# Schedule of the LSTM gate pre-activation fills across the steps of a block, and removal of two semaphores

A Trainium2 kernel in raw Bass, reviewed for correctness before it was run.

## The reference

~~~python
import numpy as np
import jax
import jax.numpy as jnp
def _softmax(x, axis=-1):
    return jax.nn.softmax(x, axis=axis)
def _gelu(x):
    return jax.nn.gelu(x, approximate=True)
def _silu(x):
    return jax.nn.silu(x)
def _sigmoid(x):
    return jax.nn.sigmoid(x)
def _layernorm(x, axis=-1, eps=1e-05):
    m = jnp.mean(x, axis=axis, keepdims=True)
    v = jnp.var(x, axis=axis, keepdims=True)
    return (x - m) / jnp.sqrt(v + eps)
def _scatter_add(tgt, idx, src, axis=0):
    return tgt.at[idx].add(src)
def _segment_sum(src, seg, n):
    return jax.ops.segment_sum(src, seg, n)
kernel_name = 'mk_adaln_attn_ffn_d1_seqx_r8_4520e3'
def setup_inputs(seed: int=0):
    np.random.seed(seed)
    _w = jnp.asarray
    def _rec_inputs():
        import jax
        import jax.numpy as jnp
        _rk = jax.random.key(seed)
        x = -0.000125 + 0.9999 * jax.random.normal(jax.random.fold_in(_rk, 1), (16, 128, 128), jnp.float32)
        _lenS = 128 - jax.random.randint(jax.random.fold_in(_rk, 7), (16,), 0, max(1, 128 // 4) + 1, jnp.int32)
        _lenS2 = 128 - jax.random.randint(jax.random.fold_in(_rk, 8), (16,), 0, max(1, 128 // 4) + 1, jnp.int32)
        cond_1024 = 0.00513981 + 1.0024 * jax.random.normal(jax.random.fold_in(_rk, 11), (16, 128), jnp.float32)
        return (x, cond_1024)
    x, cond_1024 = _rec_inputs()
    def _L0_cond_setup():
        import jax, jax.numpy as jnp
        import numpy as np
        IN_FEATURES = 128
        OUT_FEATURES = 128
        BATCH = 32
        SEQ = 128
        EPS = 1e-08
        key = jax.random.key(seed)
        k1, k2, k3 = jax.random.split(key, 3)
        Efou = jax.random.normal(k1, (BATCH, SEQ, IN_FEATURES), dtype=jnp.float32)
        y = jax.random.normal(k2, (BATCH, IN_FEATURES), dtype=jnp.float32)
        weight = jax.random.normal(k3, (IN_FEATURES, OUT_FEATURES), dtype=jnp.float32)
        return {'Efou': Efou, 'y': y, 'weight': weight}
    _L0_cond_all = _L0_cond_setup()
    _L0_cond_in = {k: v for k, v in _L0_cond_all.items() if k in ('weight',)}
    del _L0_cond_all
    def _L0_attn_setup():
        import jax, jax.numpy as jnp
        import numpy as np
        GROUP_SIZE = 64
        NUM_HEADS = 16
        NUM_KV_HEADS = 4
        ROPE_BASE = 10000.0
        def rms_norm(x):
            eps = jnp.asarray(jnp.finfo(x.dtype).eps, x.dtype)
            return x * jax.lax.rsqrt(jnp.mean(x * x, axis=-1, keepdims=True) + eps)
        def ternary_weight(w, g=GROUP_SIZE):
            wb = w.astype(jnp.bfloat16)
            wg = wb.reshape(-1, g)
            scale = jnp.clip(jnp.mean(jnp.abs(wg), axis=-1, keepdims=True), 1e-08)
            q = jnp.clip(jnp.round(wg / scale), -1, 1)
            wq = (q * scale).reshape(w.shape)
            return wb + jax.lax.stop_gradient(wq - wb)
        def ternary_linear(x, w):
            wt = ternary_weight(w).astype(x.dtype)
            return x @ wt.T
        def apply_rotary_emb(x, cos, sin):
            half = x.shape[-1] // 2
            x1, x2 = (x[..., :half], x[..., half:])
            return jnp.concatenate((x1 * cos + x2 * sin, x1 * -sin + x2 * cos), axis=-1)
        def rotary_tables(seq_len, head_dim, dtype):
            inv_freq = 1.0 / ROPE_BASE ** (jnp.arange(0, head_dim, 2, dtype=jnp.float32) / head_dim)
            freqs = jnp.outer(jnp.arange(seq_len, dtype=jnp.float32), inv_freq)
            cos = jnp.cos(freqs)[None, :, None, :].astype(dtype)
            sin = jnp.sin(freqs)[None, :, None, :].astype(dtype)
            return (cos, sin)
        key = jax.random.key(seed)
        k1, k2, k3 = jax.random.split(key, 3)
        dim = 128
        q_size = NUM_HEADS * (dim // NUM_HEADS)
        kv_size = NUM_KV_HEADS * (dim // NUM_HEADS)
        return {'x': jax.random.normal(k1, (2, 256, dim), dtype=jnp.float32), 'w_qkv': jax.random.normal(k2, (q_size + 2 * kv_size, dim), dtype=jnp.float32) * 0.02, 'w_proj': jax.random.normal(k3, (dim, dim), dtype=jnp.float32) * 0.02, 'q_gain': jnp.ones((NUM_HEADS,), dtype=jnp.float32)}
    _L0_attn_all = _L0_attn_setup()
    _L0_attn_in = {k: v for k, v in _L0_attn_all.items() if k in ('w_qkv', 'w_proj', 'q_gain')}
    del _L0_attn_all
    def _L0_cond2_setup():
        import jax, jax.numpy as jnp
        import numpy as np
        import math
        D = 128
        H = 128
        key = jax.random.key(seed)
        k1, k2, k3, k4 = jax.random.split(key, 4)
        x = jax.random.normal(k1, (64, 64, D), dtype=jnp.float32)
        h0 = jax.random.normal(k2, (64, H), dtype=jnp.float32)
        Wx = jax.random.normal(k3, (D, 4 * H), dtype=jnp.float32) / math.sqrt(D)
        Wh = jax.random.normal(k4, (H, 4 * H), dtype=jnp.float32) / math.sqrt(H)
        b = jnp.zeros((4 * H,), dtype=jnp.float32)
        return {'x': x, 'h0': h0, 'Wx': Wx, 'Wh': Wh, 'b': b}
    _L0_cond2_all = _L0_cond2_setup()
    _L0_cond2_in = {k: v for k, v in _L0_cond2_all.items() if k in ('Wx', 'Wh', 'b')}
    del _L0_cond2_all
    def _L0_ffn_setup():
        import jax, jax.numpy as jnp
        import numpy as np
        QMAX = 127.0
        def _ste_round(v):
            return v + jax.lax.stop_gradient(jnp.round(v) - v)
        def _act_fake_quant(x, clip_factor):
            scale = jax.nn.sigmoid(clip_factor) * jnp.max(jnp.abs(x)) / QMAX
            return jnp.clip(_ste_round(x / scale), -QMAX - 1.0, QMAX) * scale
        def _weight_fake_quant(w):
            scale = jnp.max(jnp.abs(w), axis=1, keepdims=True) / QMAX
            return jnp.clip(_ste_round(w / scale), -QMAX - 1.0, QMAX) * scale
        key = jax.random.key(seed)
        k1, k2, k3, k4 = jax.random.split(key, 4)
        B, S, H, I = (8, 1024, 128, 352)
        return {'x': jax.random.normal(k1, (B, S, H), dtype=jnp.float32), 'clip_x': jnp.full((1,), 4.0, dtype=jnp.float32), 'clip_down': jnp.full((1,), 4.0, dtype=jnp.float32), 'w_gate': jax.random.normal(k2, (I, H), dtype=jnp.float32) * 0.02, 'w_up': jax.random.normal(k3, (I, H), dtype=jnp.float32) * 0.02, 'w_down': jax.random.normal(k4, (H, I), dtype=jnp.float32) * 0.02}
    _L0_ffn_all = _L0_ffn_setup()
    _L0_ffn_in = {k: v for k, v in _L0_ffn_all.items() if k in ('clip_x', 'clip_down', 'w_gate', 'w_up', 'w_down')}
    del _L0_ffn_all
    return {'x': x, 'cond_1024': cond_1024, 'L0_cond_weight': _L0_cond_in['weight'], 'L0_attn_w_qkv': _L0_attn_in['w_qkv'], 'L0_attn_w_proj': _L0_attn_in['w_proj'], 'L0_attn_q_gain': _L0_attn_in['q_gain'], 'L0_cond2_Wx': _L0_cond2_in['Wx'], 'L0_cond2_Wh': _L0_cond2_in['Wh'], 'L0_cond2_b': _L0_cond2_in['b'], 'L0_ffn_clip_x': _L0_ffn_in['clip_x'], 'L0_ffn_clip_down': _L0_ffn_in['clip_down'], 'L0_ffn_w_gate': _L0_ffn_in['w_gate'], 'L0_ffn_w_up': _L0_ffn_in['w_up'], 'L0_ffn_w_down': _L0_ffn_in['w_down']}
def reference(x, cond_1024, L0_cond_weight, L0_attn_w_qkv, L0_attn_w_proj, L0_attn_q_gain, L0_cond2_Wx, L0_cond2_Wh, L0_cond2_b, L0_ffn_clip_x, L0_ffn_clip_down, L0_ffn_w_gate, L0_ffn_w_up, L0_ffn_w_down):
    import jax
    import jax.numpy as jnp
    def _L0_cond_ref(Efou, y, weight):
        import jax, jax.numpy as jnp
        import numpy as np
        IN_FEATURES = 128
        OUT_FEATURES = 128
        BATCH = 32
        SEQ = 128
        EPS = 1e-08
        scale = 1.0 / np.sqrt(np.float32(weight.shape[0]))
        ys = y * scale
        d = jax.lax.rsqrt(jnp.einsum('bi,io->bo', ys * ys, weight * weight) + EPS)
        out = jnp.einsum('bsi,io->bso', Efou * ys[:, None, :], weight) * d[:, None, :]
        return out
    def _L0_attn_ref(x, w_qkv, w_proj, q_gain):
        import jax, jax.numpy as jnp
        import numpy as np
        GROUP_SIZE = 64
        NUM_HEADS = 16
        NUM_KV_HEADS = 4
        ROPE_BASE = 10000.0
        def rms_norm(x):
            eps = jnp.asarray(jnp.finfo(x.dtype).eps, x.dtype)
            return x * jax.lax.rsqrt(jnp.mean(x * x, axis=-1, keepdims=True) + eps)
        def ternary_weight(w, g=GROUP_SIZE):
            wb = w.astype(jnp.bfloat16)
            wg = wb.reshape(-1, g)
            scale = jnp.clip(jnp.mean(jnp.abs(wg), axis=-1, keepdims=True), 1e-08)
            q = jnp.clip(jnp.round(wg / scale), -1, 1)
            wq = (q * scale).reshape(w.shape)
            return wb + jax.lax.stop_gradient(wq - wb)
        def ternary_linear(x, w):
            wt = ternary_weight(w).astype(x.dtype)
            return x @ wt.T
        def apply_rotary_emb(x, cos, sin):
            half = x.shape[-1] // 2
            x1, x2 = (x[..., :half], x[..., half:])
            return jnp.concatenate((x1 * cos + x2 * sin, x1 * -sin + x2 * cos), axis=-1)
        def rotary_tables(seq_len, head_dim, dtype):
            inv_freq = 1.0 / ROPE_BASE ** (jnp.arange(0, head_dim, 2, dtype=jnp.float32) / head_dim)
            freqs = jnp.outer(jnp.arange(seq_len, dtype=jnp.float32), inv_freq)
            cos = jnp.cos(freqs)[None, :, None, :].astype(dtype)
            sin = jnp.sin(freqs)[None, :, None, :].astype(dtype)
            return (cos, sin)
        bsz, seqlen, dim = x.shape
        head_dim = dim // NUM_HEADS
        q_size = NUM_HEADS * head_dim
        kv_size = NUM_KV_HEADS * head_dim
        qkv = ternary_linear(x, w_qkv)
        q = qkv[..., :q_size].reshape(bsz, seqlen, NUM_HEADS, head_dim)
        k = qkv[..., q_size:q_size + kv_size].reshape(bsz, seqlen, NUM_KV_HEADS, head_dim)
        v = qkv[..., q_size + kv_size:].reshape(bsz, seqlen, NUM_KV_HEADS, head_dim)
        q, k = (rms_norm(q), rms_norm(k))
        cos, sin = rotary_tables(seqlen, head_dim, q.dtype)
        q = apply_rotary_emb(q, cos, sin)
        k = apply_rotary_emb(k, cos, sin)
        q = q * q_gain.astype(q.dtype)[None, None, :, None]
        rep = NUM_HEADS // NUM_KV_HEADS
        kr = jnp.repeat(k, rep, axis=2)
        vr = jnp.repeat(v, rep, axis=2)
        scale = 1.0 / jnp.sqrt(jnp.asarray(head_dim, q.dtype))
        scores = jnp.einsum('bqhd,bkhd->bhqk', q, kr) * scale
        causal = jnp.tril(jnp.ones((seqlen, seqlen), dtype=bool))
        scores = jnp.where(causal[None, None], scores, jnp.asarray(-jnp.inf, scores.dtype))
        probs = jax.nn.softmax(scores, axis=-1)
        y = jnp.einsum('bhqk,bkhd->bqhd', probs, vr).reshape(bsz, seqlen, dim)
        return ternary_linear(rms_norm(y), w_proj)
    def _L0_cond2_ref(x, h0, Wx, Wh, b):
        import jax, jax.numpy as jnp
        import numpy as np
        import math
        D = 128
        H = 128
        Hdim = h0.shape[1]
        xW = jnp.einsum('ntd,dk->ntk', x, Wx) + b
        c0 = jnp.zeros_like(h0)
        def step(carry, xw_t):
            prev_h, prev_c = carry
            a = xw_t + prev_h @ Wh
            i = jax.nn.sigmoid(a[:, :Hdim])
            f = jax.nn.sigmoid(a[:, Hdim:2 * Hdim])
            o = jax.nn.sigmoid(a[:, 2 * Hdim:3 * Hdim])
            g = jnp.tanh(a[:, 3 * Hdim:])
            next_c = f * prev_c + i * g
            next_h = o * jnp.tanh(next_c)
            return ((next_h, next_c), next_h)
        xW_t = jnp.swapaxes(xW, 0, 1)
        _, hs = jax.lax.scan(step, (h0, c0), xW_t)
        hn = jnp.swapaxes(hs, 0, 1)
        return hn
    def _L0_ffn_ref(x, clip_x, clip_down, w_gate, w_up, w_down):
        import jax, jax.numpy as jnp
        import numpy as np
        QMAX = 127.0
        def _ste_round(v):
            return v + jax.lax.stop_gradient(jnp.round(v) - v)
        def _act_fake_quant(x, clip_factor):
            scale = jax.nn.sigmoid(clip_factor) * jnp.max(jnp.abs(x)) / QMAX
            return jnp.clip(_ste_round(x / scale), -QMAX - 1.0, QMAX) * scale
        def _weight_fake_quant(w):
            scale = jnp.max(jnp.abs(w), axis=1, keepdims=True) / QMAX
            return jnp.clip(_ste_round(w / scale), -QMAX - 1.0, QMAX) * scale
        xq = _act_fake_quant(x, clip_x[0])
        gate = jnp.einsum('bsh,ih->bsi', xq, _weight_fake_quant(w_gate))
        up = jnp.einsum('bsh,ih->bsi', xq, _weight_fake_quant(w_up))
        h = _act_fake_quant(jax.nn.silu(gate) * up, clip_down[0])
        return jnp.einsum('bsi,hi->bsh', h, _weight_fake_quant(w_down))
    x = x + _L0_attn_ref(_L0_cond_ref(x, cond_1024, L0_cond_weight), L0_attn_w_qkv, L0_attn_w_proj, L0_attn_q_gain)
    x = x + _L0_ffn_ref(_L0_cond2_ref(x, cond_1024, L0_cond2_Wx, L0_cond2_Wh, L0_cond2_b), L0_ffn_clip_x, L0_ffn_clip_down, L0_ffn_w_gate, L0_ffn_w_up, L0_ffn_w_down)
    return x
_drawn_inputs = setup_inputs
def setup_inputs(seed=0):
    import zlib
    import numpy as np
    out = dict(_drawn_inputs(seed))
    spreads = {'L0_attn_q_gain': (1.0, 0.6), 'L0_cond2_b': (0.0, 0.8)}
    factors = {'L0_cond2_Wx': 8.0,
     'L0_cond2_Wh': 8.0,
     'L0_ffn_w_gate': 8.0,
     'L0_ffn_w_up': 8.0,
     'L0_ffn_w_down': 8.0}
    for name, (base, spread) in spreads.items():
        noise = np.random.default_rng([zlib.crc32(name.encode()), seed]).standard_normal(out[name].shape)
        drawn = base * np.exp(spread * noise) if base else spread * noise
        out[name] = jnp.asarray(drawn.astype(out[name].dtype))
    for name, factor in factors.items():
        out[name] = (out[name] * factor).astype(out[name].dtype)
    return out
~~~

## The kernel before

This version passed the check below.

Parts that the change does not touch are left out, as marked.

~~~python
from contextlib import ExitStack
import numpy as np
import concourse.bass as bass
from concourse import mybir
ALU = mybir.AluOpType
ACT = mybir.ActivationFunctionType
AX = mybir.AxisListType
F32 = mybir.dt.float32
F16 = mybir.dt.float16
BF16 = mybir.dt.bfloat16
I32 = mybir.dt.int32
P = 128
ROPE_BASE = 10000.0
QMAX = 127.0
MAGIC = 1.5 * 2.0 ** 23
MASKED = -3.0e38
FP32_EPS = 2.0 ** -23
H_SCALE = 8192.0
GATE_ORDER_IFO = 3
def adaln_attention_lstm_ffn(nc, xT, condT, cond_w, w_qkv, w_proj, q_gain, Wx, Wh, b, clip_x,
                             clip_down, w_gate, w_up, w_down, rope, outT):
    D, B, S = xT.shape
    HEADS = q_gain.shape[0]
    HD = D // HEADS
    KV = (w_qkv.shape[0] - D) // (2 * HD)
    REP = HEADS // KV
    NQKV = w_qkv.shape[0]
    NQK = (HEADS + KV) * HD
    GROUP = 64
    GATES = Wx.shape[1] // P
    I = w_gate.shape[0]
    IC = -(-I // P)
    I_LAST = I - (IC - 1) * P
    STACK = 32
    assert D == P and S == P and HD == 8 and REP == 4 and KV == 4
    TOK = B * S
    QUAD = 4 * S
    NQUAD = TOK // QUAD
    BANK_STEPS = 512 // (GATES * B)
    ROWS = STACK
    BLOCKS = S // ROWS
    BODY = ROWS
    with ExitStack() as ctx:
        def sb(name, shape, dt):
            return ctx.enter_context(nc.sbuf_tensor(name, shape, dt))
        def sem(name):
            return ctx.enter_context(nc.semaphore(name))
        bank = [ctx.enter_context(nc.psum_tensor(f"bank{i}", [P, 512], F32)) for i in range(8)]
        xT_sb = sb("xT_sb", [P, B, S], F32)
        cond_sb = sb("cond_sb", [P, B], F32)
        condw_sb = sb("condw_sb", [P, D], F32)
        w_nat = sb("w_nat", [P, 3, D], F32)
        gain_sb = sb("gain_sb", [P, HEADS], F32)
        wx_sb = sb("wx_sb", [P, GATES * P], F32)
        wh_sb = sb("wh_sb", [P, GATES * P], F32)
        bias_sb = sb("bias_sb", [1, GATES * P], F32)
        clip_sb = sb("clip_sb", [P, 2], F32)
        ffn_nat = sb("ffn_nat", [P, 3, 3 * P], F32)
        rope_sb = sb("rope_sb", [P, 2, HD], F32)
        ident_f = sb("ident_f", [P, P], F32)
        ident_h = sb("ident_h", [P, P], F16)
        ident_b = sb("ident_b", [P, P], BF16)
        mask_rows = sb("mask_rows", [P, KV, ROWS], BF16)
        mask_cols = sb("mask_cols", [P, BLOCKS, HEADS, ROWS], BF16)
        fence = sb("fence", [P, 2], F32)
        ones_row = sb("ones_row", [1, P], F32)
        ones_3 = sb("ones_3", [3, BANK_STEPS * B], BF16)
        ysT = sb("ysT", [P, B], F32)
        ys_sq = sb("ys_sq", [P, B], F32)
        condw_sq = sb("condw_sq", [P, D], F32)
        demod = sb("demod", [P, B], F32)
        rs_tmp = sb("rs_tmp", [P, B * (HEADS + KV)], F32)
        rs_x = sb("rs_x", [P, B * (HEADS + KV)], F32)
        rms = sb("rms", [P, B * (HEADS + KV)], F32)
        mod_x = sb("mod_x", [P, B, S], F32)
        modT = sb("modT", [P, B, S], F32)
        qkv = sb("qkv", [P, B, NQKV], F32)
        sq_rot = sb("sq_rot", [P, 2 * B * NQK], F32)
        sq, rot = sq_rot[:, 0:B * NQK], sq_rot[:, B * NQK:2 * B * NQK]
        qT_all = sq_rot[:, 0:B * P * REP // 2].bitcast(F16).rearrange("p (k b q) -> p k b q", k=BLOCKS, b=B)
        q_stack = sb("q_stack", [P, B, REP, KV, STACK], F16)
        k_stack = sb("k_stack", [P, B, KV, STACK], F16)
        neg_max = sb("neg_max", [P, B, BLOCKS * KV], F32)
        m_stack = sb("m_stack", [P, 2, BLOCKS, KV, STACK], F16)
        qT = sb("qT", [P, 2, BLOCKS, REP, ROWS], F16)
        probs = sb("probs", [P, 2, HEADS * ROWS], F32)
        v_all = mod_x[:, :, :].rearrange("p b (g e) -> p b g e", g=KV)
        yT_sb = sb("yT_sb", [P, 2, REP, 4, ROWS], F32)
        recip = sb("recip", [P, 2, HEADS], F32)
        y_tok = sb("y_tok", [P, NQUAD, D], F32)
        y_sq = sb("y_sq", [P, NQUAD, D], F32)
        y_sum = sb("y_sum", [P, NQUAD], F32)
        rms_y = sb("rms_y", [P, 3, NQUAD], F32)
        yn_tok = sb("yn_tok", [P, NQUAD, D], F32)
        ynT = sb("ynT", [P, B * ROWS], F32)
        x1T = sb("x1T", [P, S, B], F32)
        tw = sb("tw", [P, 3, D], F32)
        twT = sb("twT", [P, 3, D], F32)
        tw_b = sb("tw_b", [P, 3, D], BF16)
        tw_q = sb("tw_q", [P, 3, D], F32)
        tw_r = sb("tw_r", [P, 3, D], BF16)
        tw_s = sb("tw_s", [P, 6], BF16)
        tw_i = sb("tw_i", [P, 6], F32)
        gain_n = sb("gain_n", [P, HEADS], F32)
        gain_max = sb("gain_max", [P, 4], F32)
        wh_hi = sb("wh_hi", [P, GATES * P], F16)
        wh_lo = sb("wh_lo", [P, GATES * P], F16)
        bias_r = sb("bias_r", [1, GATES * P], F32)
        bias_part = sb("bias_part", [1, 3, GATES * P], BF16)
        bias_3 = sb("bias_3", [3, GATES * P], BF16)
        h0_f = sb("h0_f", [P, B], F32)
        gates_sb = sb("gates_sb", [P, 2, (GATES + 1) * B], F32)
        prod = sb("prod", [P, 2 * B], F32)
        o_scaled = sb("o_scaled", [P, B], F32)
        tanh_c = sb("tanh_c", [P, B], F32)
        h_hi = sb("h_hi", [P, 2, B], F16)
        h_lo = sb("h_lo", [P, 2, B], F16)
        hidden = modT[:, :, :].rearrange("p b s -> p (b s)")
        wmax = sb("wmax", [P, 4], F32)
        wexp = sb("wexp", [P, 4], I32)
        fmax = sb("fmax", [P, 3, 3], F32)
        fscale = sb("fscale", [P, 3, 3], F32)
        finv = sb("finv", [P, 3, 3], F32)
        fq_f = sb("fq_f", [P, 3, 3 * P], F32)
        fq = sb("fq", [P, 3, 3 * P], BF16)
        fqT = sb("fqT", [P, 3, IC, P], BF16)
        sig = sb("sig", [P, 2], F32)
        amax = sb("amax", [P, 8], F32)
        xscale = sb("xscale", [P, 8], F32)
        gu_scale = sb("gu_scale", [P, 2, 3], F32)
        xq = sb("xq", [P, TOK], BF16)
        silu_g = sb("silu_g", [P, 2, QUAD], F32)
        h_ffn = sb("h_ffn", [P, IC, TOK], F32)
        h_max = sb("h_max", [P, NQUAD * IC], F32)
        hid_max = sb("hid_max", [P, S // BANK_STEPS], F32)
        kT_rows = h_ffn[:, 0:2, :].rearrange("p k t -> p (k t)").bitcast(F16).rearrange("p (b g k) -> p b g k", b=B, g=KV)
        silu_p = xT_sb[:, 0:8, :].rearrange("p (u b) s -> p u (b s)", u=2)
        up_p = xT_sb[:, 8:16, :].rearrange("p (u b) s -> p u (b s)", u=2)
        hq = q_stack[:, :, :, :, :].rearrange("p b j g e -> p (b j g e)")[:, 0:IC * TOK].bitcast(BF16).rearrange(
            "p (k t) -> p k t", k=IC)
        out_sb = sb("out_sb", [P, 2, QUAD], F32)
        H2 = HD // 2
        rot4 = rot.rearrange("p (b h e) -> p b h e", b=B, e=HD)
        sq4 = sq.rearrange("p (b h e) -> p b h e", b=B, e=HD)
        qk = qkv[:, :, 0:NQK].rearrange("p b (h e) -> p b h e", e=HD)
        qs = q_stack[:, :, :, :, :].rearrange("p b j g e -> p b (j g) e")
        factor = wexp[:, 3:4].bitcast(F32)
        ld_x = [sem(f"ld_x{i}") for i in range(NQUAD)]
        ld_cond = sem("ld_cond")
        ld_tern = sem("ld_tern")
        ld_small = sem("ld_small")
        ld_lstm = sem("ld_lstm")
        ld_ffn = sem("ld_ffn")
        consts = sem("consts")
        pads = sem("pads")
        dve = sem("dve")
        pool = sem("pool")
        act = sem("act")
        sq_ready = sem("sq_ready")
        demod_sum = sem("demod_sum")
        modx_ready = sem("modx_ready")
        lin_ready = sem("lin_ready")
        modT_ready = sem("modT_ready")
        tern_ready = sem("tern_ready")
        ternT_psum = sem("ternT_psum")
        ternT_ready = sem("ternT_ready")
        qkv_psum = sem("qkv_psum")
        qkv_even = sem("qkv_even")
        qkv_odd = sem("qkv_odd")
        turned_qk = sem("turned_qk")
        squares = sem("squares")
        squares_summed = sem("squares_summed")
        cos_ready = sem("cos_ready")
        sin_ready = sem("sin_ready")
        rotated = sem("rotated")
        hi_ready = sem("hi_ready")
        factor_ready = sem("factor_ready")
        scaled = sem("scaled")
        finv_ready = sem("finv_ready")
        stack_ready = sem("stack_ready")
        qkT_psum = sem("qkT_psum")
        qkT_ready = sem("qkT_ready")
        scores = sem("scores")
        maxed = sem("maxed")
        stacked = sem("stacked")
        max_hi = sem("max_hi")
        max_lo = sem("max_lo")
        qall_psum = sem("qall_psum")
        qall_ready = sem("qall_ready")
        demod_read = sem("demod_read")
        v_pads = sem("v_pads")
        probs_ready = sem("probs_ready")
        yT_ready = sem("yT_ready")
        turned = sem("turned")
        v_ready = sem("v_ready")
        scores2 = sem("scores2")
        pv_done = sem("pv_done")
        inverted = sem("inverted")
        y_ready = sem("y_ready")
        y_sq_ready = sem("y_sq_ready")
        y_squares = sem("y_squares")
        rsq = sem("rsq")
        rms_ready = sem("rms_ready")
        yn_ready = sem("yn_ready")
        ynT_psum = sem("ynT_psum")
        ynT_ready = sem("ynT_ready")
        proj_psum = sem("proj_psum")
        x1_ready = sem("x1_ready")
        lstm_w = sem("lstm_w")
        bias_split = sem("bias_split")
        bias_placed = sem("bias_placed")
        wmax_ready = sem("wmax_ready")
        wmax_all = sem("wmax_all")
        preact = sem("preact")
        gates_done = sem("gates_done")
        products = sem("products")
        cell = sem("cell")
        o_ready = sem("o_ready")
        tanh_done = sem("tanh_done")
        hidden_hi = sem("hidden_hi")
        hidden_f = sem("hidden_f")
        hidden_lo = sem("hidden_lo")
        hid_maxed = sem("hid_maxed")
        ffn_q = sem("ffn_q")
        fqT_psum = sem("fqT_psum")
        fqT_ready = sem("fqT_ready")
        exp_clip = sem("exp_clip")
        amax_part = sem("amax_part")
        amax_row = sem("amax_row")
        amax_one = sem("amax_one")
        amax_all = sem("amax_all")
        xscales = sem("xscales")
        xrounded = sem("xrounded")
        xclip = sem("xclip")
        hrounded = sem("hrounded")
        xq_ready = sem("xq_ready")
        gu_scales = sem("gu_scales")
        gateup = sem("gateup")
        silu_done = sem("silu_done")
        h_done = sem("h_done")
        hmaxed = sem("hmaxed")
        up_done = sem("up_done")
        h_pool = sem("h_pool")
        hclip = sem("hclip")
        hq_ready = sem("hq_ready")
        hq_dve = sem("hq_dve")
        down_psum = sem("down_psum")
        out_ready = sem("out_ready")
        stored = [sem(f"stored{i}") for i in range(NQUAD)]
        LIN_BANKS = (0, 1, 6, 7)
        CONSTS, PADS = 11, 8
        GATE_SCALES = ((slice(0, GATE_ORDER_IFO * P), 0.5), (slice(GATE_ORDER_IFO * P, GATES * P), 1.0))
        ORDER = (IC - 1,) + tuple(range(IC - 1))
        POOLED = IC - 1
        PIECES_H = [(0, slice(k, k + 1)) for k in range(IC)] + [(c, slice(0, IC)) for c in range(1, NQUAD - 1)] + [
            (NQUAD - 1, slice(k, k + 1)) for k in range(IC)]
        ON_DVE = IC
        block = ctx.enter_context(nc.Block())
        EXP_AT, PV_AT, YT_AT = 1, 1, 2
        TOK_AT = YT_AT + 3
        LAST_TOK_AT = TOK_AT + B - 4
        Y_AT = TOK_AT + 4
        RMS_AT = LAST_TOK_AT + 3
        TURN_AT = RMS_AT + 4
        YNT_AT, PROJ_AT = TURN_AT + 1, TURN_AT + 1
        RESIDUAL_AT = PROJ_AT + 2
        SLOTS = RESIDUAL_AT + 1
        RSQ = 11
        def head_rows(g):
            return slice(STACK * g, STACK * (g + 1))
        @block.sync
        def _(sp):
            sp.dma_start(cond_sb[:, :], condT).then_inc(ld_cond, 16)
            sp.dma_start(condw_sb[:, :], cond_w).then_inc(ld_cond, 16)
            for r in range(NQUAD):
                sp.dma_start(xT_sb[:, 4 * r:4 * r + 4, :], xT[:, 4 * r:4 * r + 4, :]).then_inc(ld_x[r], 16)
            sp.wait_ge(consts, 1)
            sp.dma_start(w_nat[:, 0, :], w_qkv[0:P, :]).then_inc(ld_tern, 16)
            sp.dma_start(w_nat[0:NQKV - P, 1, :], w_qkv[P:NQKV, :]).then_inc(ld_tern, 16)
            sp.dma_start(w_nat[:, 2, :], w_proj).then_inc(ld_tern, 16)
            sp.dma_start(rope_sb[:, :, :], rope).then_inc(ld_small, 16)
            sp.dma_start(gain_sb[:, :], q_gain.partition_broadcast(P)).then_inc(ld_small, 16)
            sp.dma_start(clip_sb[:, 0:1], clip_x.partition_broadcast(P)).then_inc(ld_small, 16)
            sp.dma_start(clip_sb[:, 1:2], clip_down.partition_broadcast(P)).then_inc(ld_small, 16)
            sp.dma_start(wh_sb[:, :], Wh).then_inc(ld_lstm, 16)
            sp.dma_start(wx_sb[:, :], Wx).then_inc(ld_lstm, 16)
            sp.dma_start(bias_sb[:, :], b.unsqueeze(0)).then_inc(ld_lstm, 16)
            sp.wait_ge(pads, 6)
            for m, w in enumerate((w_gate, w_up)):
                sp.dma_start(ffn_nat[:, m, 0:(IC - 1) * P].rearrange("p (c d) -> p c d", c=IC - 1),
                             w[0:(IC - 1) * P, :].rearrange("(c p) d -> p c d", p=P)).then_inc(ld_ffn, 16)
                sp.dma_start(ffn_nat[0:I_LAST, m, (IC - 1) * P:IC * P], w[(IC - 1) * P:I, :]).then_inc(ld_ffn, 16)
            sp.dma_start(ffn_nat[:, 2, 0:I], w_down).then_inc(ld_ffn, 16)
            sp.wait_ge(bias_split, 4)
            for part in range(3):
                sp.dma_start(bias_3[part:part + 1, :], bias_part[:, part, :]).then_inc(bias_placed, 16)
            for c in range(NQUAD):
                sp.wait_ge(out_ready, c + 1)
                sp.dma_start(outT[:, c * QUAD:(c + 1) * QUAD], out_sb[:, c % 2, :]).then_inc(stored[c], 16)
            for c in range(NQUAD):
                sp.wait_ge(stored[c], 16)
        @block.gpsimd
        def _(gp):
            nc.gpsimd.memset(w_nat[NQKV - P:P, 1, :], 0.0).then_inc(consts, 1)
            gp.wait_ge(consts, 1)
# ... lines 306 to 417 left out
        def _(ac):
# ... lines 419 to 495 left out
            def lstm_step(t, s):
                now, nxt = s % 2, (s + 1) % 2
                ac.wait_ge(preact, t + 1)
                slot = (s % BANK_STEPS) * GATES * B
                nc.scalar.activation(gates_sb[:, now, 0:GATES * B],
                                     bank[(s // BANK_STEPS) % 2][:, slot:slot + GATES * B], ACT.Tanh,
                                     scale=scale).then_inc(gates_done, 1)
                ac.wait_ge(cell, t + 1)
# ... lines 504 to 551 left out
        def _(pe):
# ... lines 553 to 602 left out
                                     start=(j == 0), stop=True, skip_group_check=True)
                for k in range(BLOCKS):
                    ins = nc.tensor.matmul(out[:, k, :, :], m_stack[:, c, k, :, :].rearrange("p g e -> p (g e)"),
                                           ident_h[:, :], start=False, stop=True, skip_group_check=True)
                ins.then_inc(qall_psum, 1)
            pe.wait_ge(stack_ready, 1)
            pe.wait_ge(demod_read, 1)
            transpose_stacks(0, 0, True)
            def max_pair(i, first, last, halves=1, second=False):
                for c in range(2):
                    bt = 2 * i + c
                    if halves == 2 and c == 1:
                        pe.wait_ge(stack_ready, 2)
                    if not (last and c == 1):
                        transpose_stacks(bt + 1, 1 - c, first and c == 0)
                    score_rows(bt, c, first and c == 0)
                    if not first:
                        query_stacks(bt - 2, c, second)
            max_pair(0, True, False)
            max_pair(1, False, False, second=True)
            with pe.Fori(2, B // 4 - 1) as i:
                max_pair(i, False, False)
            max_pair(B // 4 - 1, False, False, 2)
            with pe.Fori(B // 4, B // 2 - 1) as i:
                max_pair(i, False, False)
            max_pair(B // 2 - 1, False, True)
            for c in range(2):
                query_stacks(B - 2 + c, c, False)
            def score_cols(k, bt, c, first):
                n = k * B + bt
                if not first:
                    pe.wait_ge(probs_ready, n - 1)
                nc.tensor.matmul(bank[2 + c][:, :], ident_b[:, :],
                                 mask_cols[:, bass.ds(k, 1), :, :].rearrange("p k h q -> p (k h q)"), start=True, stop=True,
                                 skip_group_check=True)
                for g in range(KV):
                    ins = nc.tensor.matmul(bank[2 + c][:, g * P:(g + 1) * P], kT_rows[:, bt, g, :],
                                           qT_all[:, bass.ds(k, 1), bt, :].rearrange("p k q -> p (k q)"), start=False, stop=True,
                                           skip_group_check=True)
                ins.then_inc(scores2, 1)
            def weigh_values(k, bt, c, first):
                n = k * B + bt
                pe.wait_ge(probs_ready, n + 1)
                if not first:
                    pe.wait_ge(yT_ready, n - 1)
                    if bt == 1:
                        pe.wait_ge(ynT_ready, k)
                for g in range(KV):
                    ins = nc.tensor.matmul(bank[5 + 2 * c][head_rows(g), 0:P], v_all[:, bt, g, :],
                                           probs[:, c, g * P:(g + 1) * P], start=True, stop=True,
                                           tile_position=(0, STACK * g))
                ins.then_inc(pv_done, 1)
            def turn_quad(k, quad, heads, first):
                if heads[0] == 0:
                    pe.wait_ge(yT_ready, B * k + 4 * quad + 4)
                    if quad > 0 or not first:
                        pe.wait_ge(y_ready, NQUAD * k + quad)
                for j in heads:
                    ins = nc.tensor.transpose(bank[6][:, j * P:(j + 1) * P],
                                              yT_sb[:, quad % 2, j, :, :].rearrange("p b q -> p (b q)"), ident_f[:, :])
                    if j == REP - 1:
                        ins.then_inc(turned, 1)
            def turn_block(k):
                pe.wait_ge(yn_ready, k + 1)
                for quad in range(NQUAD):
                    ins = nc.tensor.transpose(bank[7][:, quad * P:(quad + 1) * P], yn_tok[:, quad, :], ident_f[:, :])
                ins.then_inc(ynT_psum, 1)
            def project(k, half, first):
                if half == 0:
                    pe.wait_ge(ynT_ready, k + 1)
                    if not first:
                        pe.wait_ge(x1_ready, k)
                cols = slice(half * B * ROWS // 2, (half + 1) * B * ROWS // 2)
                nc.tensor.matmul(bank[4][:, cols], twT[:, 2, :], ynT[:, cols], start=True, stop=True).then_inc(proj_psum, 1)
            def attend(k, s, first=False):
                if s < B:
                    score_cols(k, s, s % 2, first and s < 2)
                if PV_AT <= s < PV_AT + B:
                    bt = s - PV_AT
                    weigh_values(k, bt, bt % 2, first and bt < 2)
                if TOK_AT <= s < LAST_TOK_AT:
                    turn_quad(k, (s - TOK_AT) // 4, [(s - TOK_AT) % 4], first)
                if s == LAST_TOK_AT:
                    turn_quad(k, NQUAD - 1, range(REP), first)
                if s == TURN_AT:
                    turn_block(k)
                if PROJ_AT <= s < PROJ_AT + 2:
                    project(k, s - PROJ_AT, first)
            pe.wait_ge(qall_ready, B)
            pe.wait_ge(maxed, BLOCKS * B)
            pe.wait_ge(pads, PADS)
            pe.wait_ge(v_ready, 1)
            def fill_piece(dst, chunk, piece, done=False):
                g = piece % GATES
                out = bank[dst][:, :].rearrange("p (s g b) -> p s g b", g=GATES, b=B)[:, :, g, :]
                if piece < GATES:
                    nc.tensor.matmul(out, bias_3[:, g * P:(g + 1) * P], ones_3[:, :],
                                     start=(piece == 0), stop=False, skip_group_check=True)
                else:
                    ins = nc.tensor.matmul(out, wx_sb[:, g * P:(g + 1) * P],
                                           x1T[:, bass.ds(chunk * BANK_STEPS, BANK_STEPS), :],
                                           start=False, stop=done, skip_group_check=True)
                    if done:
                        ins.then_inc(preact, 1)
            def first_state():
                pe.wait_ge(lstm_w, 1)
                pe.wait_ge(bias_placed, 48)
                for piece in range(GATES):
                    fill_piece(0, 0, piece)
                for g in range(GATES):
                    nc.tensor.matmul(bank[0][:, g * B:(g + 1) * B], wh_sb[:, g * P:(g + 1) * P], h0_f[:, :],
                                     start=False, stop=False, skip_group_check=True)
            for s in range(SLOTS):
                attend(0, s, True)
                if s == LAST_TOK_AT:
                    first_state()
            pe.wait_ge(x1_ready, 1)
            for piece in range(GATES, 2 * GATES):
                fill_piece(0, 0, piece, done=(piece == 2 * GATES - 1))
            fill_piece(1, 1, 0)
            PIECES = ([0], [1], [2], [3], [], [4], [5], [6, 7])
            def recur(t, u, chunk, fill, ready=None):
                slot = u % BANK_STEPS
                dst, part = (u // BANK_STEPS) % 2, (u + 1) % 2
                def products_of(w, h):
                    for g in range(GATES):
                        col = (slot * GATES + g) * B
                        ins = nc.tensor.matmul(bank[dst][:, col:col + B], w[:, g * P:(g + 1) * P], h[:, part, :],
                                               start=False, stop=True, skip_group_check=True)
                    return ins
                pe.wait_ge(hidden_hi, t)
                products_of(wh_hi, h_hi)
                products_of(wh_lo, h_hi)
                pe.wait_ge(hidden_lo, t)
                products_of(wh_hi, h_lo).then_inc(preact, 1)
                if fill:
                    for piece in PIECES[slot]:
                        if piece == GATES and ready is not None:
                            pe.wait_ge(x1_ready, ready)
                        fill_piece(1 - dst, chunk, piece)
            def lstm_body(i, last):
                for s in range(BODY):
                    if last and s == BODY - 1:
                        continue
                    chunk = i * (BODY // BANK_STEPS) + (s + 1) // BANK_STEPS + 1
                    recur(i * BODY + s + 1, (s + 1) % BODY, chunk, not (last and s + 1 >= BODY - BANK_STEPS),
                          i + 2 if not last and BODY - BANK_STEPS <= s + 1 < BODY else None)
                    if not last:
                        attend(i + 1, s)
            with pe.Fori(0, BLOCKS - 1) as i:
                lstm_body(i, False)
            lstm_body(BLOCKS - 1, True)
            pe.wait_ge(ffn_q, 3)
            for m in range(2):
                for k in range(IC):
                    rows = P if k < IC - 1 else I_LAST
                    nc.tensor.transpose(bank[6][:, :].bitcast(BF16)[:, (m * IC + k) * P:(m * IC + k) * P + P],
                                        fq[:, m, k * P:(k + 1) * P], ident_b[:, :])
            for k in range(IC):
                ins = nc.tensor.transpose(bank[7][:, :].bitcast(BF16)[:, k * P:k * P + P],
                                          fq[:, 2, k * P:(k + 1) * P], ident_b[:, :])
            ins.then_inc(fqT_psum, 1)
            def spread_max(n):
                pe.wait_ge(amax_part, n + 1)
                nc.tensor.transpose(bank[0][0:1, 0:P], amax[:, 4 * n:4 * n + 1], ident_f[:, :]).then_inc(amax_row, 1)
                pe.wait_ge(amax_one, n + 1)
                nc.tensor.matmul(bank[1][:, 0:1], ones_row[:, :], amax[0:1, 4 * n + 1:4 * n + 2], start=True,
                                 stop=True).then_inc(amax_all, 1)
            spread_max(0)
            pe.wait_ge(fqT_ready, 2)
            for c in range(NQUAD):
                pe.wait_ge(xq_ready, c + 1)
                for i, k in enumerate(ORDER):
                    n, rows = c * IC + i, (P if k < IC - 1 else I_LAST)
                    if c >= 1:
                        pe.wait_ge(silu_done, n - IC + 1)
                        if i < POOLED:
                            pe.wait_ge(up_done, (c - 1) * POOLED + i + 1)
                        else:
                            pe.wait_ge(h_done, c)
                    for m in range(2):
                        ins = nc.tensor.matmul(bank[2 + 2 * i + m][0:rows, :], fqT[:, m, k, 0:rows],
                                               xq[:, c * QUAD:(c + 1) * QUAD], start=True, stop=True)
                    ins.then_inc(gateup, 1)
            spread_max(1)
            for c in range(NQUAD):
                for k in range(IC):
                    rows = P if k < IC - 1 else I_LAST
                    piece = max(n for n, (cn, ks) in enumerate(PIECES_H) if cn == c and ks.start <= k)
                    if piece == ON_DVE:
                        pe.wait_ge(hq_dve, 1)
                    else:
                        pe.wait_ge(hq_ready, piece + 1 - (piece > ON_DVE))
                    ins = nc.tensor.matmul(bank[2 + c][:, :], fqT[0:rows, 2, k, :],
                                           hq[0:rows, k, c * QUAD:(c + 1) * QUAD], start=(k == 0),
                                           stop=(k == IC - 1))
                ins.then_inc(down_psum, 1)
        @block.vector
        def _(v):
            V = nc.vector
            done = [0]
            def then(ins):
                done[0] += 1
                ins.then_inc(dve, 1)
                v.wait_ge(dve, done[0])
            def side_by_side(one, other):
                one().then_inc(dve, 1)
                other().then_inc(dve, 1)
                done[0] += 2
                v.wait_ge(dve, done[0])
            def rsqrt_links(out, x, tmp):
                return [lambda: V.tensor_scalar(tmp.bitcast(I32), x.bitcast(I32), 1, None, ALU.logical_shift_right),
                        lambda: V.tensor_scalar(out.bitcast(I32), tmp.bitcast(I32), -1.0, float(0x5F3759DF), ALU.mult, ALU.add)
                        ] + 3 * [
                        lambda: V.tensor_tensor(tmp, out, out, ALU.mult),
                        lambda: V.scalar_tensor_tensor(out=tmp, in0=tmp, scalar=-0.5, in1=x, op0=ALU.mult, op1=ALU.mult),
                        lambda: V.scalar_tensor_tensor(out=out, in0=tmp, scalar=1.5, in1=out, op0=ALU.add, op1=ALU.mult)]
            v.wait_ge(ld_cond, 32)
            then(V.tensor_scalar(ysT[:, :], cond_sb[:, :], float(np.float32(1.0) / np.sqrt(np.float32(D))), None, ALU.mult))
            then(V.tensor_tensor(ys_sq[:, :], ysT[:, :], ysT[:, :], ALU.mult))
            V.tensor_tensor(condw_sq[:, :], condw_sb[:, :], condw_sb[:, :], ALU.mult).then_inc(sq_ready, 1)
            for r in range(NQUAD):
                v.wait_ge(ld_x[r], 16)
                V.tensor_tensor(mod_x[:, 4 * r:4 * r + 4, :], xT_sb[:, 4 * r:4 * r + 4, :],
                                ysT[:, 4 * r:4 * r + 4].unsqueeze(2).broadcast_to([P, 4, S]),
                                ALU.mult).then_inc(modx_ready, 1)
            v.wait_ge(demod_sum, 1)
            V.tensor_scalar(rs_x[:, 0:B], bank[3][:, 0:B], 1e-8, None, ALU.add).then_inc(demod_read, 1)
            v.wait_ge(demod_read, 1)
            v.wait_ge(ld_tern, 48)
            grp = "p c (g e) -> p (c g) e"
            tb = tw_b[:, :, :].rearrange(grp, e=GROUP)
            tq = tw_q[:, :, :].rearrange(grp, e=GROUP)
            tr = tw_r[:, :, :].rearrange(grp, e=GROUP)
            wide = [P, 6, GROUP]
            links = rsqrt_links(demod[:, :], rs_x[:, 0:B], rs_tmp[:, 0:B])
            side_by_side(links[0], lambda: V.tensor_copy(tw_b[:, :, :], w_nat[:, :, :]))
            side_by_side(links[1], lambda: V.tensor_reduce(tw_i[:, :], tb, AX.X, ALU.add, apply_absolute_value=True))
            side_by_side(links[2], lambda: V.tensor_scalar(tw_s[:, :], tw_i[:, :], 1.0 / GROUP, None, ALU.mult))
            side_by_side(links[3], lambda: V.tensor_scalar(tw_s[:, :], tw_s[:, :], 1e-8, None, ALU.max))
            side_by_side(links[4], lambda: V.reciprocal(tw_i[:, :], tw_s[:, :]))
            side_by_side(links[5], lambda: V.tensor_tensor(tr, tb, tw_i[:, :].unsqueeze(2).broadcast_to(wide), ALU.mult))
            side_by_side(links[6], lambda: V.tensor_scalar(tq, tr, MAGIC, MAGIC, ALU.add, ALU.subtract))
            side_by_side(links[7], lambda: V.tensor_scalar(tq, tq, 1.0, -1.0, ALU.min, ALU.max))
            side_by_side(links[8], lambda: V.tensor_tensor(tr, tq, tw_s[:, :].unsqueeze(2).broadcast_to(wide), ALU.mult))
            side_by_side(links[9], lambda: V.tensor_tensor(tr, tr, tb, ALU.subtract))
            side_by_side(links[10], lambda: V.tensor_tensor(tr, tr, tb, ALU.add))
            V.tensor_copy(tw[:, 0:2, :], tw_r[:, 0:2, :])
            V.tensor_copy(tw[:, 2, :].rearrange("p (j g e) -> p g j e", g=KV, j=REP),
                          tw_r[:, 2, :].rearrange("p (g j e) -> p g j e", g=KV, j=REP)).then_inc(tern_ready, 1)
            def modulated(r):
                v.wait_ge(lin_ready, r + 1)
                V.tensor_tensor(modT[:, 4 * r:4 * r + 4, :],
                                bank[LIN_BANKS[r]][:, :].rearrange("p (b s) -> p b s", b=4),
                                demod[:, 4 * r:4 * r + 4].unsqueeze(2).broadcast_to([P, 4, S]),
                                ALU.mult).then_inc(modT_ready, 1)
            modulated(0)
# ... lines 860 to 868 left out
            NH = B * (HEADS + KV) // 2
            HB = B // 2
# ... lines 871 to 1030 left out
            def lstm_step(i, t, s):
                now, nxt = s % 2, (s + 1) % 2
                G = gates_sb
# ... lines 1034 to 1047 left out
                if s % BANK_STEPS == BANK_STEPS - 1:
                    piece = i * (BODY // BANK_STEPS) + s // BANK_STEPS
                    V.tensor_reduce(hid_max[:, bass.ds(piece, 1)],
                                    hidden[:, bass.ds(piece * BANK_STEPS * B, BANK_STEPS * B)],
                                    AX.X, ALU.max, apply_absolute_value=True).then_inc(hid_maxed, 1)
            with v.Fori(0, BLOCKS - 1) as i:
# ... lines 1054 to 1124 left out
def kernel(x, cond_1024, L0_cond_weight, L0_attn_w_qkv, L0_attn_w_proj, L0_attn_q_gain, L0_cond2_Wx, L0_cond2_Wh,
# ... lines 1126 to 1128 left out
    B, S, D = x.shape
# ... lines 1130 to 1143 left out
    args = [nc.dram_tensor(k, a.shape, mybir.dt.from_np(a.dtype), kind="ExternalInput").ap() for k, a in arrays.items()]
    args.append(nc.dram_tensor("outT", (D, S * B), F32, kind="ExternalOutput").ap())
# ... lines 1146 to 1149 left out
~~~

## The change

Each PSUM bank holds the gate pre-activations of eight LSTM steps. While one bank is consumed, the tensor engine fills the other with eight pieces, four of bias and four of `Wx` products. The change gives each of the 32 steps of a block its own entry in `PIECES`. In the first three banks of a block the bias pieces go in pairs, so the `Wx` pieces start earlier and the last step carries one piece instead of two. The fourth bank keeps the old order because its input `x1T` becomes ready late. Two semaphores that are no longer needed are dropped.

~~~diff
--- before.py
+++ after.py
@@ -154,9 +154,8 @@
         consts = sem("consts")
         pads = sem("pads")
         dve = sem("dve")
         pool = sem("pool")
-        act = sem("act")
         sq_ready = sem("sq_ready")
         demod_sum = sem("demod_sum")
         modx_ready = sem("modx_ready")
         lin_ready = sem("lin_ready")
@@ -181,9 +180,8 @@
         qkT_psum = sem("qkT_psum")
         qkT_ready = sem("qkT_ready")
         scores = sem("scores")
         maxed = sem("maxed")
-        stacked = sem("stacked")
         max_hi = sem("max_hi")
         max_lo = sem("max_lo")
         qall_psum = sem("qall_psum")
         qall_ready = sem("qall_ready")
@@ -719,9 +717,9 @@
             pe.wait_ge(x1_ready, 1)
             for piece in range(GATES, 2 * GATES):
                 fill_piece(0, 0, piece, done=(piece == 2 * GATES - 1))
             fill_piece(1, 1, 0)
-            PIECES = ([0], [1], [2], [3], [], [4], [5], [6, 7])
+            PIECES = 3 * ([0, 1], [2, 3], [], [4], [], [5], [6], [7]) + ([0], [1], [2], [3], [], [4], [5], [6, 7])
             def recur(t, u, chunk, fill, ready=None):
                 slot = u % BANK_STEPS
                 dst, part = (u // BANK_STEPS) % 2, (u + 1) % 2
                 def products_of(w, h):
@@ -735,9 +733,9 @@
                 products_of(wh_lo, h_hi)
                 pe.wait_ge(hidden_lo, t)
                 products_of(wh_hi, h_lo).then_inc(preact, 1)
                 if fill:
-                    for piece in PIECES[slot]:
+                    for piece in PIECES[u]:
                         if piece == GATES and ready is not None:
                             pe.wait_ge(x1_ready, ready)
                         fill_piece(1 - dst, chunk, piece)
             def lstm_body(i, last):
~~~

## The check

The check is the build for the chip, then a run in the instruction-level simulator with its race detector on. The run must end, and the outputs must be finite and agree with the reference within bounds. The ways it can end:

A. it passes
B. a data race: two accesses to the same memory (SBUF, PSUM or DRAM) that nothing orders, a PSUM bank conflict among them
C. a semaphore race: a wait that different increments can meet, or an increment or clear that is not ordered with a wait and can change what the wait sees
D. deadlock or hang: instructions wait on each other for ever, whether the build finds the cycle, the simulator stops, or the run times out
E. NaN or inf turns up in an output or on the way
F. wrong values: finite, but they differ from the reference by more than the check allows
G. a read of memory that was never written or still holds another tile's data, or an access out of bounds
H. the build refuses the kernel: no space, an operand or instruction that the hardware rules do not allow, or a check of the builder such as low-precision accumulation
I. the chip stops the program with an error

## The review, before the run

**Constants.** `BANK_STEPS` = 512 // (4·16) = 8, `BODY` = 32 and `BLOCKS` = 4. `PIECES` now has 3·8 + 8 = 32 entries. The index `u = (s + 1) % BODY` runs over 0..31, so nothing is out of range.

**Bank reuse.** At u = 8 the fill targets bank 0. Its last reader is the tanh of the previous step, and `pe.wait_ge(hidden_hi, t)` comes after that step's gates were read. The same holds at u = 0, 16 and 24. Two pieces instead of one after that wait are equally ordered. Safe.

**`x1_ready`.**
- Pieces 4 to 7 read `x1T` of `chunk`. For u = 1..23 the chunk is at most 4i+3, inside block i, which was already waited for (`pe.wait_ge(x1_ready, 1)` or the previous trip's `ready`).
- For u = 24..31 the list is the old one, and piece 4 at u = 29 still waits for `i + 2`.
- At u = 0 only bias pieces run. Safe.

**Semaphore counts.** `preact` is raised once per step by `products_of(wh_hi, h_lo)`, plus once in the prologue. The fills inside `recur` raise nothing. No count moves, and the wait for `x1_ready` keeps its place at u = 29, so no new hang or semaphore race.

**Dropped semaphores.** `act` and `stacked` have no use in the shown lines. A use in an omitted line would break the build, which is unlikely.

**Coverage of each chunk.** Each chunk needs pieces 0 to 7 exactly once.
- Chunks 2 and 3 of trip 0 (u = 8..15 and 16..23) get [0,1], [2,3], 4, 5, 6, 7. Complete.
- Chunk 4 (u = 24..31) gets the old list. Complete.
- Chunk 5 starts at s = 31 of trip 0: u = 0, chunk = 0·4 + 4 + 1 = 5, pieces 0 and 1. Trip 1 continues with u = 1, pieces 2 and 3. Complete. Chunks 9 and 13 follow the same pattern.
- In the last body u = 16..23 fills chunk 15, and u ≥ 24 fills nothing. Correct.
- Chunk 1 is the exception. The loop enters at s = 0, u = 1, because step 0 is done by `first_state`. Entry `PIECES[0]` is therefore never executed for chunk 1, and the prologue must stand in for it.

The prologue still reads `fill_piece(1, 1, 0)`, which matched the old entry `[0]`. The new entry 0 is `[0, 1]` and entry 1 is `[2, 3]`. Chunk 1 gets 0 from the prologue, then 2, 3, 4, 5, 6, 7. Piece 1, the bias of gate 1 (the forget gate in i, f, o, g order), is never issued.

**What the missing piece does in PSUM.** Piece 0 has `start=(piece == 0)`. The Trainium skill's PSUM page says such a matmul clears the written-bits of the whole bank over the quadrants written. The forget-gate columns of bank 1 thus have clear bits when piece 5 arrives with `start=False`. It overwrites instead of adding, so no stale data or NaN enters. The result is `x @ Wx` for that gate without its bias, and the recurrent products then add to it.

**Size of the error.** The inputs draw `L0_cond2_b` as 0.8 times a standard normal, not zeros. The forget gate is off by that pre-activation shift in steps 8 to 15 for every batch. The cell state carries the error forward, and `Wh` scaled by 8 makes the recurrence sensitive, so later steps diverge too. The hidden state feeds the FFN and its global activation scale. The output stays finite because the gates are tanh-bounded.

**Least trusted place:** the prologue line `fill_piece(1, 1, 0)` against `PIECES[0] = [0, 1]`. It needs `fill_piece(1, 1, 1)` beside it.

Chances: A 3%, B 1%, C 1%, D 1%, E 1%, F 90%, G 1%, H 2%, I 0%.

Forecast: F

## The result

The version gave wrong values.

~~~text
output 0 (16, 128, 128): relative error 2.681e-01 (under 2e-2 is asked for); farthest at (0, 123, 94): 1.9164185523986816 for -1.5731385946273804
~~~

## The repair

A later version passed the same check. Against the failing version:

~~~diff
--- before.py
+++ after.py
@@ -712,35 +712,35 @@
                                      start=False, stop=False, skip_group_check=True)
             for s in range(SLOTS):
                 attend(0, s, True)
                 if s == LAST_TOK_AT:
                     first_state()
             pe.wait_ge(x1_ready, 1)
             for piece in range(GATES, 2 * GATES):
                 fill_piece(0, 0, piece, done=(piece == 2 * GATES - 1))
             fill_piece(1, 1, 0)
-            PIECES = 3 * ([0, 1], [2, 3], [], [4], [], [5], [6], [7]) + ([0], [1], [2], [3], [], [4], [5], [6, 7])
+            PIECES = ([0], [1], [2], [3], [], [4], [5], [6, 7])
             def recur(t, u, chunk, fill, ready=None):
                 slot = u % BANK_STEPS
                 dst, part = (u // BANK_STEPS) % 2, (u + 1) % 2
                 def products_of(w, h):
                     for g in range(GATES):
                         col = (slot * GATES + g) * B
                         ins = nc.tensor.matmul(bank[dst][:, col:col + B], w[:, g * P:(g + 1) * P], h[:, part, :],
                                                start=False, stop=True, skip_group_check=True)
                     return ins
                 pe.wait_ge(hidden_hi, t)
                 products_of(wh_hi, h_hi)
                 products_of(wh_lo, h_hi)
                 pe.wait_ge(hidden_lo, t)
                 products_of(wh_hi, h_lo).then_inc(preact, 1)
                 if fill:
-                    for piece in PIECES[u]:
+                    for piece in PIECES[slot]:
                         if piece == GATES and ready is not None:
                             pe.wait_ge(x1_ready, ready)
                         fill_piece(1 - dst, chunk, piece)
             def lstm_body(i, last):
                 for s in range(BODY):
                     if last and s == BODY - 1:
                         continue
                     chunk = i * (BODY // BANK_STEPS) + (s + 1) // BANK_STEPS + 1
                     recur(i * BODY + s + 1, (s + 1) % BODY, chunk, not (last and s + 1 >= BODY - BANK_STEPS),
~~~

## Which parts matter

Each of these was run through the same check:

- only the part of the repair at lines 721 to 721 (from `PIECES = 3 * ([0, 1], [2, 3], [], [4], [], [5], [6], [7]) + ([0], [1],`) of the failing version: was refused by the build ("IndexError: tuple index out of range /   line 549, in adaln_attention_lstm_ffn: @block.tensor /   line 751, in _: lstm_body(i, False)")
- only the part of the repair at lines 737 to 737 (from `for piece in PIECES[u]:`) of the failing version: deadlocked ("DeadlockException: Deadlock detected! / simulate(): machine quiescent with 8 timeline(s) still parked — deadlock: /   core 0 I-220: parked on SemWait { wait: SyncWait { sync_type: semaphore, id: 152, ant_name: Some("y_ready"), wait_mode: sem_ge_reg, wait_value: None, wait_reg: Some("Pool_tmp_217") }, receive_overhead_ns: 35 }")

## Why

**Fault.** The new table and the prologue no longer agree about who issues the first pieces of chunk 1.

Bank 1 first holds chunk 1, steps 8 to 15. Step 0 is prepared by `first_state`, so `lstm_body` starts at s = 0 with `recur(1, 1, chunk, ...)`, where u = 1 and chunk = 0 + 0 + 1 = 1. Entry 0 of `PIECES` is therefore never executed for chunk 1. The line `fill_piece(1, 1, 0)` before the loop stands in for it.

That line was right for the old entry `[0]`. The new table begins `([0, 1], [2, 3], [], [4], [], [5], [6], [7])`. The prologue issues piece 0, and u = 1 to 7 issue 2, 3, 4, 5, 6 and 7. Piece 1 is never issued: it is the bias matmul for column group 1, the forget gate in the reference's order.

Later chunks do not lose it. Chunks 5, 9 and 13 reach `PIECES[0]` at s = 31 of the preceding trip, where u = 0, and get both 0 and 1.

**From there to the tool's message.** Piece 0 has `start=(piece == 0)`, which clears the written-bits of the whole bank. Piece 5, with `start=False`, then finds clear bits in gate 1's columns and overwrites. Those columns become x·Wx without the bias, finite and free of stale data. The recurrent products add to that.

`L0_cond2_b` is drawn with spread 0.8, so the forget gate is wrong in steps 8 to 15 and the cell state carries the error on. The result is 2.681e-01 against 2e-2. The farthest element, at sequence position 123, fits an error carried forward but does not prove it.

**Repair.** The repair restores the eight-entry table and indexes it by `slot`. Entry 0 is `[0]` again and matches the prologue, so every chunk gets pieces 0 to 7 once. This is a cure, by giving up the new schedule.

The two lines only work together:
- The table alone leaves `PIECES[u]` with eight entries and u beyond 7; the build gave "tuple index out of range".
- The index alone applies the new first eight entries to all four banks. Piece 4 then moves from slot 5 to slot 3, so in the fourth bank it stands at u = 27, s = 26. There the tensor engine waits for `x1_ready` at i + 2. In code order `attend(i + 1, 26)` comes after `recur`, and with `PROJ_AT` = 25 it is the call that issues the second half of `project`. If the residual needs both halves, which the name and place of `RESIDUAL_AT` = 27 suggest, the engine waits for work it has not yet issued. The producer of `x1_ready` is in omitted lines, and the message names a wait on `y_ready`, so this chain is inferred.

If that chain holds, the deadlock also shows why the failing version kept the old order for the fourth bank. It comes from the mixed version, not from the fault here.

The smallest repair that keeps the new schedule would be `fill_piece(1, 1, 1)` after `fill_piece(1, 1, 0)`. Not run.

The removal of `act` and `stacked` has nothing to do with it: the version built and ran to an end, and the repair leaves them removed.

**Not settled.** No run isolates the missing piece. That it accounts for the whole error rests on counting.

## On a chip

Yes: the bias matmul is absent from the instruction stream, so a chip would compute the same biasless forget gate for steps 8 to 15. The Trainium skill's PSUM page says a matmul without the first flag overwrites where the bit is clear, so piece 5 would overwrite there as well. No chip run is shown.

## The review in hindsight

The forecast was right in letter, and in cause as far as the counting shows. The deciding step was to list pieces 0 to 7 for each chunk separately instead of checking only that the table as a whole held every piece. That showed chunk 1 entering the table at u = 1, with the prologue line `fill_piece(1, 1, 0)` standing in for an entry that had become `[0, 1]`.

It then followed the written-bits and concluded finite values rather than stale reads, and used the non-zero draw of `L0_cond2_b` to argue that the error would be large enough to see.

Its proposed line `fill_piece(1, 1, 1)` has not been run; the repair that passed went back to the old table instead.

## What to carry to other kernels

When a per-step work table is rearranged, look for a prologue that does by hand what an unexecuted first entry would have done, and change the two together. Count the pieces for each buffer's first fill separately from the steady state: here only chunk 1 lost one. The missing accumulation piece raised no error here, because the next matmul into those cleared columns overwrites them. A table whose entries also carry waits cannot be shifted in one region without checking what the same engine has yet to issue.
